# A change to a kernel

A Trainium2 kernel in raw Bass. Each change is traced through the code before it is run; then its result is given, and at the end why.

## The inputs

From the reference program:

~~~python
kernel_name = 'mk_conv_seq_d4_conv_nhwc512_r4_7338f1'
~~~

The reference program's inputs, by name, type and shape:

~~~text
x: float32 [8, 32, 32, 128]
L0_conv_gn_scale: float32 [128]
L0_conv_gn_bias: float32 [128]
L0_conv_w_qkv: float32 [128, 384]
L0_conv_w_out: float32 [128, 128]
L0_conv_b_out: float32 [128]
L1_conv_t: float32 [8]
L1_conv_gn_scale: float32 [128]
L1_conv_gn_bias: float32 [128]
L1_conv_w_qkv: float32 [128, 384]
L1_conv_b_qkv: float32 [384]
L1_conv_w_out: float32 [128, 128]
L1_conv_b_out: float32 [128]
L2_conv_ln_g: float32 [128]
L2_conv_ln_b: float32 [128]
L2_conv_Wq: float32 [128, 128]
L2_conv_bq: float32 [128]
L2_conv_Wk: float32 [128, 128]
L2_conv_bk: float32 [128]
L2_conv_Wv: float32 [128, 128]
L2_conv_bv: float32 [128]
L2_conv_Wp: float32 [128, 128]
L2_conv_bp: float32 [128]
L3_conv_gamma: float32 [128]
L3_conv_beta: float32 [128]
L3_conv_wq: float32 [128, 128]
L3_conv_bq: float32 [128]
L3_conv_wk: float32 [128, 128]
L3_conv_bk: float32 [128]
L3_conv_wv: float32 [128, 128]
L3_conv_bv: float32 [128]
L3_conv_wp: float32 [128, 128]
L3_conv_bp: float32 [128]
~~~

## The kernel

This version passes the check below. Parts that the changes do not touch are left out, as marked.

~~~python
from contextlib import ExitStack
import numpy as np
import concourse.bass as bass
from concourse import mybir
P = 128
IMAGES, TOKENS, CHANNELS = 8, 1024, 128
HEADS, HD = 8, 16
GROUP = 4
KT = TOKENS // P
HALF = TOKENS // 2
QT = KT // 2
LAYERS_WITH_HEADS = 2
HEAD_STAGES = [(0, 0), (0, 1)] + [s for i in range(IMAGES - 2) for s in ((1, i), (0, i + 2))] + [(1, 6), (1, 7)]
FULL_STAGES = [(2, 0), (2, 1)] + [s for i in range(IMAGES - 2) for s in ((3, i), (2, i + 2))] + [(3, 6), (3, 7)]
FULLS_AFTER = {4: 1, 6: 2, 8: 2, 10: 2, 12: 2, 14: 2, 15: 5}
ROUNDS_OF_STAGE = 4
STAGE_SLOTS = KT * ROUNDS_OF_STAGE
# ... lines 18 to 23 stand in the diff
HEAD_SCALE = float(HD) ** -0.5
FULL_SCALE = float(CHANNELS) ** -0.5
GN_EPS, LN_EPS = 1e-5, 1e-3
Q_PART = [0, 0, 1]
K_PART = [0, 1, 0]
PARTS = 2
PARTS_RING = 3
STACK = HD * len(Q_PART)
SHIFT = 2
SHIFTS = 2 * SHIFT
ROWS = P // 2
# ... lines 35 to 40 left out
NO_BANK = ("stats", "apply", "lnstats0", "lnstats1", "lnapply0", "lnapply1")
TAKEN_BY_ACT = ("in", "up", "back", "q", "k", "v")
PROJECTIONS = ("k0", "k1", "q0", "q1", "v0", "v1")
SPLIT = ("k0", "k1", "q0", "q1")
NORM = ("stats", "gn1", "gn2", "apply")
def half_of(name):
    return int(name[-1]) if name[-1] in "01" else 0
# ... lines 48 to 54 stand in the diff
        for g in range(len(HEAD_STAGES)):
            for s in range(STAGE_SLOTS):
                self.head_beat[g, s] = len(self.beats)
                self.beats.append(("head", STAGE_SLOTS * g + s))
            for _ in range(KT * FULLS_AFTER.get(g, 0)):
                self.full_beat[n] = len(self.beats)
                self.beats.append(("full", n))
                n += 1
        self.full_tiles = n
        self.full_index = {s: k for k, s in enumerate(FULL_STAGES)}
        self.head_index = {s: g for g, s in enumerate(HEAD_STAGES)}
# ... lines 66 to 77 stand in the diff
    def h(self, g, slot):
# ... lines 79 to 101 stand in the diff
                    self.put(at[n] + 2, ("read", g, n[0]))
            self.available[g] = at["q1"]
        return end
    def place_chunks(self):
# ... lines 106 to 150 stand in the diff
        ready = [0] * len(HEAD_STAGES)
        for g, b in self.available.items():
            slots = self.STACK_SLOTS
            while slots > 0:
# ... lines 155 to 166 stand in the diff
            while slots > 0 and due > 0:
# ... lines 168 to 176 stand in the diff
                to += 1
                span = time[to] - time[at]
                if (least[to] - done[at]) / span >= low:
                    if (least[to] - done[at]) / span > high:
                        to, slope = high_at, high
                        break
                    low, low_at = (least[to] - done[at]) / span, to
                if (most[to] - done[at]) / span <= high:
                    if (most[to] - done[at]) / span < low:
                        to, slope = low_at, low
                        break
                    high, high_at = (most[to] - done[at]) / span, to
            else:
                to, slope = low_at, low
# ... lines 191 to 202 stand in the diff
                order.append(("chunk", n, 0, i))
                if n in SPLIT:
                    order.append(("write", i, SPLIT.index(n)))
                if n in ("k1", "q1"):
# ... lines 207 to 273 stand in the diff
        self.gn, self.ln, self.roots, self.tile_nth = {}, {}, {}, {}
        self.pairs_before, pairs_held = {}, {}
# ... lines 276 to 282 stand in the diff
            if kind == "tile":
# ... lines 284 to 294 stand in the diff
            if kind == "chunk" and item[1] == "stats":
                self.gn[item[2:]] = len(self.gn)
            if kind == "chunk" and item[1] == "lnstats0":
                self.ln[item[2:]] = len(self.ln)
            if kind == "chunk" and item[1] in ("gn2", "lnstats1"):
                self.roots[item[2:]] = len(self.roots)
            if kind == "pair":
                half = item[1] % 2
            elif kind == "scores":
                half = item[1] % 2
            if kind in ("pair", "scores"):
                self.pairs_before[item], pairs_held[half] = pairs_held.get(half), item
        phase = []
        first = {}
        for b, (kind, n) in enumerate(self.beats):
            if kind == "head":
# ... lines 311 to 316 left out
        for b, (kind, n) in enumerate(self.beats):
            if kind == "head":
                at = self.prob[n]
                self.probs_before["exp", n] = probs_held.get(at)
                probs_held[at] = ("values", n)
            else:
                if n % 2 == 0:
                    at = 2 - n // 2 % 2
# ... lines 325 to 330 left out
        for item in self.order:
# ... lines 332 to 335 left out
        for item in self.order:
# ... lines 337 to 347 left out
def attention_blocks(nc, x, weights, vectors, averages, out):
    plan = Plan()
    with ExitStack() as ctx:
        def sb(name, shape, dt=F32):
            return ctx.enter_context(nc.sbuf_tensor(name, shape, dt))
        def psum(name, shape, dt=F32):
            return ctx.enter_context(nc.psum_tensor(name, shape, dt))
        def sem(name):
            return ctx.enter_context(nc.semaphore(name))
# ... lines 357 to 364 left out
        x0 = sb("x0", [P, 2, TOKENS])
        h1 = sb("h1", [P, 2, TOKENS])
        h = sb("h", [P, TOKENS])
        x2tok = sb("x2tok", [P, KT, CHANNELS])
        y2 = sb("y2", [P, 2, KT, CHANNELS])
        q_full = sb("q_full", [P, 2, TOKENS])
        k_full = sb("k_full", [P, 2, TOKENS])
        v_full = sb("v_full", [P, 2, KT, CHANNELS])
        whole = sb("whole", [P, 2, HALF])
        parts = sb("parts", [P, PARTS_RING, PARTS, HALF], F32R)
        q_stack = sb("q_stack", [P, 2 * HEAD_PAIRS * TOKENS], F32R)
        k_stack = sb("k_stack", [P, 2 * HEAD_PAIRS * TOKENS], F32R)
        v_heads = sb("v_heads", [P, 2, KT, HEADS, 2 * HD])
# ... lines 378 to 384 stand in the diff
        stats = sb("stats", [P, KT, nc.vector.BN_STATS_DIM])
        mv = sb("mv", [P, KT, 2])
        gmean = sb("gmean", [P, 1])
        dev = sb("dev", [P, 1])
        var_in = sb("var_in", [P, 1])
# ... lines 390 to 394 left out
        sum1 = sb("sum1", [P, SUMS])
        inv1 = sb("inv1", [P, SUMS])
        qs = q_stack[:, :].rearrange("p (i a h t) -> p i a h t", i=2, a=2, h=HEAD_PAIRS)
        ks = k_stack[:, :].rearrange("p (i a h t) -> p i a h t", i=2, a=2, h=HEAD_PAIRS)
        tmp_columns = tmp[:, :, :].rearrange("p j c -> p (j c)")
# ... lines 400 to 406 stand in the diff
        def w_of(layer, n):
            return w[:, (3 * layer + n) * P:(3 * layer + n + 1) * P]
        def w_out(layer, g=0):
            n = 12 + (2 * layer + g if layer < 2 else 2 + layer)
            return w[:, n * P:(n + 1) * P]
        def vec_of(layer, n):
            return vec[:, 5 * layer + n:5 * layer + n + 1]
        pairs = psum("pairs", [P, 2, 2, HALF])
        outs = psum("outs", [P, HALF])
        work = psum("work", [P, WORK_BANKS, HALF])
        scratch = {n: nc.dram_tensor(f"{n}_scratch", [PARTS, 2 * HEADS, HD, HALF], F32, kind="Internal").ap()
                   for n in "qk"}
# ... lines 419 to 424 stand in the diff
        value_bias = sem("value_bias")
        biases_ready = sem("biases_ready")
        image_loaded = [sem("image0_loaded"), sem("image1_loaded")]
        bank_full = sem("bank_full")
        taken_by = {n: sem(f"taken_by_{n}") for n in ("act", "dve")}
# ... lines 430 to 436 left out
        stacked = {n: sem(f"{n}_stacked") for n in "qk"}
# ... lines 438 to 447 left out
        o_scaled = sem("o_scaled")
        o_ready = sem("o_ready")
# ... lines 450 to 460 left out
        def taken(*chunk):
            item = chunk if chunk[0] == "shift" else ("chunk", *chunk)
            return taken_by[plan.taker(item)], plan.takes[item] + 1
        def bank_of(item):
            return work[:, plan.bank[item], :]
        def tiles_of(half):
            return slice(QT * half, QT * (half + 1))
        def columns_of(half):
            return slice(HALF * half, HALF * (half + 1))
        def heads_of(r):
            return GROUP // 2 * (r // 2 % 2), r % 2, r // ROUNDS_OF_STAGE % 2
        def h_of(layer, i):
            return h1[:, i % 2, :] if layer == 1 else h[:, :]
# ... lines 474 to 492 left out
        with nc.Block() as block:
            @block.sync
            def _(sp):
                def load(i):
                    if i >= 2:
                        sp.wait_ge(*tmp_free(("load", i)))
                    sp.dma_start(loaded_image(i), image_at(x, i)).then_inc(image_loaded[i % 2], 16)
                def write(g, c):
                    n, half, at = SPLIT[c][0], half_of(SPLIT[c]), (4 * g + c) % PARTS_RING
                    sp.wait_ge(parts_ready, 4 * g + c + 1)
                    if g > 0:
                        sp.wait_ge(stacked[n], 96 * g)
                    to = scratch[n][:, HEADS * half:HEADS * (half + 1), :, :]
                    sp.dma_start(to.rearrange("j h r t -> (h r) j t"), parts[:, at, :, :].bitcast(F32)
                                 ).then_inc(parts_out[at], 16)
                def read(g, n):
                    to, which, first = (ks, K_PART, 0) if n == "k" else (qs, Q_PART, 2)
                    if g == 0:
                        sp.wait_ge(ones_ready, 2)
                    if g >= 2:
                        sp.wait_ge(pair_full, 2 * STAGE_SLOTS * (g - 1))
                    for c in range(4 * g + first, 4 * g + first + 2):
                        sp.wait_ge(parts_out[c % PARTS_RING], 16 * (c // PARTS_RING + 1))
                    for j, part in enumerate(which):
                        for half in range(2):
                            at = ROWS * half + HD * j
# ... lines 519 to 521 left out
                def shift(r):
                    first, a, i = heads_of(r)
                    sp.wait_ge(*taken("shift", r))
                    for half in range(2):
                        for j in range(SHIFT):
                            at = ROWS * half + STACK + j
# ... lines 528 to 531 left out
                def store(m):
# ... lines 533 to 536 left out
                    tiles = slice(2 * (m % QT) - (0 if final else 2), 2 * (m % QT) + 2)
                    sp.wait_ge(f_y, m + 1)
                    sp.dma_start(image_at(out, i)[:, tiles, :], y2[:, i % 2, tiles, :]
                                 ).then_inc(y_stored[i % 2], 16)
                for item in plan.order:
                    kind = item[0]
                    if kind == "load":
                        load(item[1])
                    elif kind == "constants":
# ... lines 546 to 551 stand in the diff
                        read(*item[1:])
                    elif kind == "shift":
                        shift(item[1])
                    elif kind == "proj":
                        store(item[1])
                sp.wait_ge(y_stored[0], 16 * 2 * IMAGES // 2)
                sp.wait_ge(y_stored[1], 16 * (2 * (IMAGES // 2 - 1) + QT))
            @block.gpsimd
            def _(pool):
                def inverse_root(layer, i):
                    n = KT if layer == 2 else 1
                    if layer == 2:
                        pool.wait_ge(ln_step, LN_STEPS * plan.ln[layer, i] + 6)
                    else:
                        pool.wait_ge(*taken("gn2", layer, i))
                    nc.gpsimd.tensor_tensor(rstd[:, 0:n], var_eps[:, 0:n], minus_half[:, 0:n],
                                            ALU.pow).then_inc(rstd_ready, 1)
                def split(g, c):
                    n = 4 * g + c
                    pool.wait_ge(*taken(SPLIT[c], *HEAD_STAGES[g]))
                    nc.gpsimd.tensor_tensor(parts[:, n % PARTS_RING, 1, :], whole[:, n % 2, :],
# ... lines 573 to 581 stand in the diff
                        pool.wait_ge(ln_step, LN_STEPS * (plan.ln[layer, i] + 1))
                        to = x2tok[:, :, :]
                    else:
                        pool.wait_ge(*taken("up1", 3, i))
                        to = y2[:, i % 2, :, :]
                    if plan.full_index[layer, i] == 0:
                        pool.wait_ge(biases_ready, 1)
                    bias = obias_row[:, layer - 2, :].unsqueeze(1).to_broadcast([P, KT, CHANNELS])
                    nc.gpsimd.tensor_tensor(to, to, bias, ALU.add).then_inc(skip_ready, 1)
                for half in range(2):
                    first = ROWS * half + ROWS // 2
                    nc.gpsimd.memset(k_stack[first:first + ROWS // 2, :].bitcast(F32), 1.0).then_inc(ones_ready, 1)
# ... lines 594 to 608 left out
            def _(act):
                def chunk(item):
                    _, name, layer, i = item
                    kind, half = kind_of(name), half_of(name)
                    cols = columns_of(half)
# ... lines 614 to 619 left out
                    bank = bank_of(item)
                    by_token = bank.rearrange("p (j c) -> p j c", c=CHANNELS)
                    act.wait_ge(bank_full, plan.use[item] + 1)
                    if kind == "in":
                        last = nc.scalar.copy(x0[:, i % 2, cols], bank)
                    elif kind == "up" and layer == 2:
                        if half == 0 and i > 0:
                            act.wait_ge(*y_done(2, i - 1, QT))
                        last = nc.scalar.copy(x2tok[:, tiles_of(half), :], by_token)
                    elif kind == "up":
                        if half == 0 and tmp_free(("up", i)):
                            act.wait_ge(*tmp_free(("up", i)))
# ... lines 632 to 635 left out
                    elif kind == "v" and layer < LAYERS_WITH_HEADS:
                        to = v_heads[:, plan.head_index[layer, i] % 2, tiles_of(half), :, 0:HD]
                        last = nc.scalar.copy(to, by_token.rearrange("p j (h d) -> p j h d", h=HEADS))
                    elif kind == "v":
                        to = v_full[:, plan.full_index[layer, i] % 2, tiles_of(half), :]
                        last = nc.scalar.copy(to, by_token)
                    else:
# ... lines 643 to 646 left out
                        if layer < LAYERS_WITH_HEADS:
# ... lines 648 to 653 left out
                            to = parts[:, n % PARTS_RING, 0, :]
                        else:
                            to = (q_full if kind == "q" else k_full)[:, plan.full_index[layer, i] % 2, cols]
                        last = nc.scalar.activation(to, bank, ACT.Identity, bias=bias, scale=scale)
                    last.then_inc(taken_by["act"], 1)
                def shift(r):
                    act.wait_ge(bank_full, plan.use["shift", r] + 1)
# ... lines 661 to 688 left out
                def full_copy(n, half):
                    act.wait_ge(f_turned, plan.turn_nth["turn", n, half] + 1)
# ... lines 691 to 716 left out
            def _(dve):
                def chunk(item):
                    _, name, layer, i = item
                    kind, half = kind_of(name), half_of(name)
                    cols = columns_of(half)
# ... lines 722 to 725 left out
                    if kind == "stats":
                        dve.wait_ge(*taken({0: "in1", 1: "out1", 3: "up1"}[layer], 0 if layer == 1 else layer, i))
# ... lines 728 to 731 left out
                        nc.vector.bn_aggr(mv[:, 0, :], stats[:, 0:2, :]).then_inc(gn_step, 1)
                    elif kind == "gn1":
                        dve.wait_ge(bank_full, plan.use[item] + 1)
                        nc.vector.tensor_copy(gmean[:, :], bank_of(item)[:, 0:1]).then_inc(taken_by["dve"], 1)
                        dve.wait_ge(*taken(name, layer, i))
# ... lines 737 to 739 left out
                        nc.vector.scalar_tensor_tensor(var_in[:, :], dev[:, :], dev[:, :], mv[:, 0, 1:2],
                                                       ALU.mult, ALU.add).then_inc(gn_step, 1)
                    elif kind == "gn2":
                        dve.wait_ge(bank_full, plan.use[item] + 1)
# ... lines 744 to 757 left out
                    elif kind == "lnstats":
                        dve.wait_ge(*taken(f"up{half}", layer, i))
# ... lines 760 to 767 left out
                        nc.vector.tensor_scalar(var_eps[:, tiles_of(half)], mv[:, tiles_of(half), 1],
                                                LN_EPS, None, ALU.add).then_inc(ln_step, 1)
                    elif kind == "lnapply":
                        if half == 0:
                            dve.wait_ge(rstd_ready, plan.roots[layer, i] + 1)
                            if tmp_free(("ln", i)):
                                dve.wait_ge(*tmp_free(("ln", i)))
# ... lines 775 to 778 left out
                    elif kind == "out":
                        x_of = x0 if layer == 0 else h1
                        dve.wait_ge(bank_full, plan.use[item] + 1)
                        if (layer, i, half) == (0, 0, 0):
                            dve.wait_ge(biases_ready, 1)
                        nc.vector.scalar_tensor_tensor(x_of[:, i % 2, cols], bank_of(item),
                                                       obias[:, layer:layer + 1], x_of[:, i % 2, cols],
                                                       ALU.add, ALU.add).then_inc(taken_by["dve"], 1)
                def shift(r):
                    dve.wait_ge(shift_hi, r + 1)
                    nc.vector.tensor_tensor(shift_parts[:, r % 2, 1, :], bank_of(("shift", r))[0:TILES // 2, 0:P],
                                            shift_parts[:, r % 2, 0, :].bitcast(F32), ALU.subtract
                                            ).then_inc(taken_by["dve"], 1)
                def tile_maximum(r, n):
                    t = plan.tile_nth["tile", r, n]
                    dve.wait_ge(tile_full, t + 1)
                    column = TILES // 2 * (n % 2) + n // 2
                    nc.vector.tensor_reduce(part_max[:, r % 2, column:column + 1], bank_of(("tile", r, n)),
                                            AX_X, ALU.max, negate=True).then_inc(tile_max, 1)
                    if n == TILES - 1:
                        dve.wait_ge(tile_max, t + 1)
                        nc.vector.tensor_reduce(neg_max[:, r % 2, :],
                                                part_max[:, r % 2, :].rearrange("p (n a) -> p n a", a=2),
# ... lines 802 to 817 stand in the diff
                                            pairs[:, n % 2, :, :].rearrange("p a k -> p (a k)"),
                                            AX_X, ALU.max, negate=True).then_inc(f_max, 1)
                def full_inverse(n):
                    dve.wait_ge(f_exp, n + 1)
                    nc.vector.reciprocal(inv1[:, n % SUMS:n % SUMS + 1], sum1[:, n % SUMS:n % SUMS + 1]
                                         ).then_inc(f_inv, 1)
                def full_output(m):
# ... lines 825 to 827 left out
                    if m % QT == 0:
# ... lines 829 to 875 left out
            def _(pe):
                def wait_for_bank(item):
                    before = plan.before[item]
                    if before is None:
                        return
                    if before[0] == "tile":
                        pe.wait_ge(tile_max, plan.tile_nth[before] + 1)
                    elif before[0] == "turn":
                        pe.wait_ge(f_copied, plan.turn_nth[before] + 1)
                    elif before[0] == "shift":
                        pe.wait_ge(*taken(*before))
                    else:
                        pe.wait_ge(*taken(*before[1:]))
                def turn(bank, half, source):
                    for j in range(QT):
                        last = nc.tensor.transpose(bank[:, P * j:P * (j + 1)], source(QT * half + j), ident)
                    return last
                def chunk(item):
                    _, name, layer, i = item
# ... lines 895 to 902 stand in the diff
                    elif kind == "up" and layer == 2:
                        pe.wait_ge(*taken(f"out{half}", 1, i))
                        last = turn(bank, half, lambda j: h1[:, i % 2, P * j:P * (j + 1)])
                    elif kind == "up":
                        pe.wait_ge(*y_done(2, i, 2 * (half + 1)))
                        last = turn(bank, half, lambda j: y2[:, i % 2, j, :])
                    elif kind == "back":
                        pe.wait_ge(ln_step, LN_STEPS * plan.ln[layer, i] + 7 + half)
                        last = turn(bank, half, lambda j: tmp[:, j, :])
                    elif kind == "gn1":
                        pe.wait_ge(gn_step, GN_STEPS * plan.gn[layer, i] + 3)
                        last = nc.tensor.matmul(bank[:, 0:1], group_avg[layer], mv[:, 0, 0:1],
                                                start=True, stop=True)
                    elif kind == "gn2":
                        pe.wait_ge(gn_step, GN_STEPS * plan.gn[layer, i] + 5)
                        last = nc.tensor.matmul(bank[:, 0:1], group_avg[layer], var_in[:, :],
                                                start=True, stop=True)
                    elif kind in ("q", "k", "v"):
                        if layer == 2:
                            pe.wait_ge(*taken(f"back{half}", 2, i))
                        else:
                            pe.wait_ge(h_ready, plan.gn[layer, i] + 1)
# ... lines 925 to 944 stand in the diff
                    nc.tensor.transpose(bank_of(("shift", r))[0:TILES // 2, 0:P], neg_max[:, r % 2, :], ident
                                        ).then_inc(bank_full, 1)
                def score_tile(r, n):
                    first, a, i = heads_of(r)
                    heads, t, keys, half = first + n // (2 * KT), n // 4 % QT, n // 2 % 2, n % 2
                    rows = slice(ROWS * half, ROWS * half + STACK)
                    if n == 0 and r % ROUNDS_OF_STAGE == 0:
                        for name in "kq":
                            pe.wait_ge(stacked[name], 96 * (r // ROUNDS_OF_STAGE + 1))
                    wait_for_bank(("tile", r, n))
                    nc.tensor.matmul(bank_of(("tile", r, n)), qs[rows, i, a, heads, P * t:P * (t + 1)],
                                     ks[rows, i, keys, heads, :], start=True, stop=True).then_inc(tile_full, 1)
                def wait_for_pairs(item):
                    before = plan.pairs_before[item]
                    if before is None:
# ... lines 960 to 964 left out
                def pair(t):
                    u, n = t // 2, t % 2
                    r, key = u // KT, u % KT
                    first, a, i = heads_of(r)
                    if key == 0 and n == 0:
                        pe.wait_ge(shift_in[r % 2], 16 * SHIFTS * (r // 2 + 1))
                    wait_for_pairs(("pair", t))
                    for half in range(2):
                        rows = slice(ROWS * half, ROWS * half + STACK + SHIFT)
# ... lines 974 to 984 left out
                def values(u):
                    r, key = u // KT, u % KT
                    first, a, i = heads_of(r)
# ... lines 988 to 999 left out
                def full_scores(n):
                    k, layer, i = full_stage(n)
                    if n % KT == 0:
                        pe.wait_ge(*taken("q1", layer, i))
                    wait_for_pairs(("scores", n))
# ... lines 1005 to 1009 left out
                def full_turn(n, half):
                    pe.wait_ge(f_exp, n + 1)
                    wait_for_bank(("turn", n, half))
                    turn(bank_of(("turn", n, half)), half, lambda j: p_full[:, n % 2, P * j:P * (j + 1)]
                         ).then_inc(f_turned, 1)
                def full_values(m, k):
                    at, layer, i = full_stage(2 * m)
                    if k == 0:
                        pe.wait_ge(*taken("v1", layer, i))
                        wait_for_outs(plan.outs_before["pv", m])
                    if k % QT == 0:
                        pe.wait_ge(f_copied, 4 * m + 3 + k // QT)
                    last = nc.tensor.matmul(outs[:, 0:2 * P], v_full[:, at % 2, k, :],
# ... lines 1023 to 1025 left out
                def full_projection(m):
                    k, layer, i = full_stage(2 * m)
                    pe.wait_ge(f_out, m + 1)
                    for j in range(2):
                        last = nc.tensor.matmul(outs[:, P * j:P * (j + 1)], o_full[:, m % 2, P * j:P * (j + 1)],
                                                w_out(layer), start=True, stop=True)
                    last.then_inc(f_proj, 1)
# ... lines 1033 to 1038 stand in the diff
                        to = outs[:, P * (n + 1):P * (n + 2)]
                        nc.tensor.matmul(to, bias_columns[:, n, :], w_out(2 + n), start=True, stop=False)
                        last = nc.tensor.matmul(to, bias_columns[:, 2 + n, :], ident, start=False, stop=True)
                    last.then_inc(value_bias, 1)
# ... lines 1043 to 1049 stand in the diff
                    elif kind == "tile":
                        score_tile(*item[1:])
                    elif kind == "shift":
                        shift(item[1])
                    elif kind == "pair":
                        pair(item[1])
                    elif kind == "values":
                        values(item[1])
                    elif kind == "scores":
                        full_scores(item[1])
                    elif kind == "turn":
                        full_turn(*item[1:])
                    elif kind == "pv":
                        full_values(*item[1:])
                    elif kind == "proj":
                        full_projection(item[1])
def kernel(**inputs):
# ... lines 1067 to 1074 left out
    def padded(w):
        n = w.shape[1]
        rows = np.zeros((HEADS, 2 * HD, n), w.dtype)
# ... lines 1078 to 1081 left out
    weights = np.concatenate([
# ... lines 1083 to 1108 left out
~~~

## The check

Each version is built for the chip and then run in the instruction-level simulator with its race detector on. The run must end, and the outputs must be finite and agree with the reference within bounds. A version can fail by a data race, a semaphore race, a deadlock, NaN or inf, wrong values, a read of memory that it has not written, or a refusal by the build. The simulator fills memory that was never written with NaN and refuses most reads of bytes that still belong to an earlier tile.

## Change 1, to the kernel above

~~~diff
--- before.py
+++ after.py
@@ -18,6 +18,7 @@
 ROUNDS = ROUNDS_OF_STAGE * len(HEAD_STAGES)
 SLOTS = KT * ROUNDS
 TILES = GROUP * KT
+PAIRS = TILES // 2
 PROB_RING = 3
 WORK_BANKS = 3
 SUMS = 8
@@ -48,7 +49,7 @@
 def kind_of(name):
     return name if name in ("gn1", "gn2") else name.rstrip("01")
 class Plan:
-    FIRST_TILES = 40
+    FIRST_PAIRS = 20
     def __init__(self):
         self.beats, self.head_beat, self.full_beat = [], {}, {}
         n = 0
@@ -66,12 +67,12 @@
         self.extra, self.available = {}, {}
         self.place_chunks()
         self.tiles = self.place_tiles()
-        self.tiles[-1] = [(n // TILES, n % TILES) for n in range(self.FIRST_TILES)]
         self.shifted = set()
         self.order = self.first()
         for b in range(len(self.beats)):
             self.order += self.beat(b)
-        self.order += self.full_end(self.full_tiles - 1, True)
+        m = self.full_tiles // 2 - 1
+        self.order += [*[("pv", m, k) for k in range(KT)], ("proj", m)]
         self.count()
     def put(self, beat, *items):
         self.extra.setdefault(beat, []).extend(items)
@@ -79,23 +80,23 @@
         return self.head_beat[g, 0] + slot
     def f(self, k, t):
         return self.full_beat[KT * k] + t
-    def chain(self, beat, layer, image, names):
+    def chain(self, beat, layer, image, names, step=1):
         for n in names:
             for m in n.split("+"):
-                self.put(beat, ("chunk", m, layer, image))
-            beat += 1
+                if step == 2:
+                    self.put(beat, ("piece", m, layer, image))
+                self.put(beat + step - 1, ("chunk", m, layer, image))
+            beat += step
         return beat
-    def project(self, beat, layer, image, names):
-        end = self.chain(beat, layer, image, names)
+    def project(self, beat, layer, image, names, step=1):
+        end = self.chain(beat, layer, image, names, step)
         if layer < LAYERS_WITH_HEADS:
             g = self.head_index[layer, image]
-            kinds = [m for n in names for m in n.split("+")]
             at = {}
-            b = beat
             for n in names:
                 for m in n.split("+"):
-                    at[m] = b
-                b += 1
+                    at[m] = beat + step - 1
+                beat += step
             for c, n in enumerate(SPLIT):
                 self.put(at[n] + 1, ("write", g, c))
                 if c % 2:
@@ -106,45 +107,47 @@
         h, f, put = self.h, self.f, self.put
         one = list(PROJECTIONS)
         two = ["k0+k1+q0+q1", "v0+v1"]
+        ln = ["up0", "up1", "lnstats0", "lnstats1", "lnapply0", "lnapply1", "back0", "back1"]
+        ln_fast = ["up0+up1", "lnstats0+lnstats1", "lnapply0+lnapply1", "back0+back1"]
+        last = IMAGES - 1
         for i in range(IMAGES):
             g0, g1 = self.head_index[0, i], self.head_index[1, i]
+            k2, k3 = self.full_index[2, i], self.full_index[3, i]
             if i >= 2:
-                before = g0 - 2
-                at = h(before, {2: 16, 3: 21, 4: 21}.get(i, 10))
+                at = h(g0 - 2, {2: 16, 3: 23, 4: 18}.get(i, 14))
                 put(at - 3, ("load", i))
-                self.chain(at, 0, i, ["in0", "in1", *NORM])
-                self.project(h(g0 - 1, 1), 0, i, one)
-            put(h(g0, 28), ("chunk", "out0", 0, i))
-            put(h(g0 + 1, 4), ("chunk", "out1", 0, i))
-            late = i == 0 or i == IMAGES - 1
-            self.chain(h(g0 + 1, 5 if late else 7), 1, i, NORM)
+                at = self.chain(at, 0, i, ["in0", "in1", "stats", "gn1", "gn2"])
+                self.chain(at + (1 if i == 4 else 0), 0, i, ["apply"])
+                self.project(h(g0 - 1, 1), 0, i, one, 1 if i < 4 else 2)
+            self.chain(h(g0, 28), 0, i, ["out0"])
+            self.chain(h(g0 + 1, 4), 0, i, ["out1"])
+            late = i in (0, last)
+            self.chain(h(g0 + 1, 5 if i == 0 else 7), 1, i, NORM)
             if late:
-                self.project(h(g1 - 1, 9), 1, i, one)
+                self.project(h(g1 - 1, 9 if i == 0 else 11), 1, i, one, 1 if i == 0 else 2)
             elif g1 - 2 in FULLS_AFTER:
-                self.project(h(g1 - 1, 0) - (KT if FULLS_AFTER[g1 - 2] == 1 else 2 * KT) + 3, 1, i,
-                             ["k0", "k1", "q0", "q1", "v0+v1"])
+                self.project(h(g1 - 1, 0) - KT * FULLS_AFTER[g1 - 2] + 3, 1, i, ["k0", "k1", "q0", "q1", "v0+v1"])
             else:
                 self.project(h(g1 - 1, 1), 1, i, one)
-            put(h(g1, 28), ("chunk", "out0", 1, i))
-            k2, k3 = self.full_index[2, i], self.full_index[3, i]
-            ln = ["up0", "up1", "lnstats0", "lnstats1", "lnapply0", "lnapply1", "back0", "back1"]
-            ln_fast = ["up0+up1", "lnstats0+lnstats1", "lnapply0+lnapply1", "back0+back1"]
+            self.chain(h(g1, 28), 1, i, ["out0"])
+            if i == 0:
+                self.chain(h(g1 + 1, 4), 1, i, ["out1"])
+            else:
+                put(h(g1, 31) + 1, ("chunk", "out1", 1, i))
             if i < 2:
-                put(h(g1 + 1, 4) if i == 0 else h(g1 + 1, 0) - KT, ("chunk", "out1", 1, i))
                 end = self.chain(h(2 * i + 3, 6 if i == 0 else 1), 2, i, ln)
-                self.project(end + 1, 2, i, one)
-            elif i < IMAGES - 1:
-                put(f(k2 - 2, 0), ("chunk", "out1", 1, i))
+                self.project(end + 1, 2, i, one, 2)
+            elif i < last:
                 self.chain(f(k2 - 1, 1), 2, i, ln_fast)
-                self.project(h(2 * i + 3, 1), 2, i, one)
+                self.project(h(2 * i + 3, 1), 2, i, one, 2)
             else:
-                put(f(k2 - 2, 0), ("chunk", "out1", 1, i))
                 self.project(self.chain(f(k2 - 1, 1), 2, i, ln_fast), 2, i, two)
             up = ["up0", "up1", *NORM]
-            if i < IMAGES - 3:
-                self.project(self.chain(h(2 * i + 6, 11), 3, i, up) + 1, 3, i, one)
-            elif i == IMAGES - 3:
-                self.project(self.chain(h(15, 9), 3, i, up) + 1, 3, i, one)
+            if i < last - 2:
+                at = h(2 * i + 6, 1 if 2 * i + 6 == 14 else 13)
+                self.project(self.chain(at, 3, i, up), 3, i, one, 2)
+            elif i == last - 2:
+                self.project(self.chain(h(15, 13), 3, i, up), 3, i, one, 2)
             else:
                 self.project(self.chain(f(k3 - 1, 1), 3, i, ["up0+up1", "stats", "gn1+gn2", "apply"]), 3, i, two)
     def place_tiles(self):
@@ -155,12 +158,12 @@
                 slots -= 1 if self.beats[b][0] == "head" else 2
                 b += 1
             ready[g] = b
-        tiles = [(r, n) for r in range(ROUNDS) for n in range(TILES)]
+        pairs = [(r, n) for r in range(ROUNDS) for n in range(PAIRS)]
         ends = len(self.beats)
-        time, most, least = [0.0], [self.FIRST_TILES], [self.FIRST_TILES]
+        time, most, least = [0.0], [self.FIRST_PAIRS], [self.FIRST_PAIRS]
         for b, (kind, _) in enumerate(self.beats):
             time.append(time[-1] + (1.0 if kind == "head" else self.FULL_BEAT_WEIGHT))
-            most.append(TILES * ROUNDS_OF_STAGE * sum(r <= b for r in ready))
+            most.append(PAIRS * ROUNDS_OF_STAGE * sum(r <= b for r in ready))
             least.append(0)
         for r in range(1, ROUNDS):
             due, slots = self.head_beat[r // ROUNDS_OF_STAGE, KT * (r % ROUNDS_OF_STAGE)], self.DUE_BEFORE
@@ -168,9 +171,9 @@
                 due -= 1
                 slots -= 1.0 if self.beats[due][0] == "head" else self.FULL_BEAT_WEIGHT
             for b in range(max(due, ready[r // ROUNDS_OF_STAGE] + 5), ends + 1):
-                least[b] = max(least[b], TILES * (r + 1))
+                least[b] = max(least[b], PAIRS * (r + 1))
         least = [min(low, high) for low, high in zip(least, most)]
-        done, at = [float(self.FIRST_TILES)], 0
+        done, at = [float(self.FIRST_PAIRS)], 0
         while at < ends:
             low, high, low_at, high_at, to = -1.0, 1e9, at, at, at
             while to < ends and low <= high:
@@ -191,12 +194,14 @@
             done += [done[at] + slope * (time[b] - time[at]) for b in range(at + 1, to + 1)]
             at = to
         counts = [int(d + 1e-6) for d in done]
-        return {b: tiles[counts[b]:counts[b + 1]] for b in range(ends)}
+        at = {b: pairs[counts[b]:counts[b + 1]] for b in range(ends)}
+        at[-1] = pairs[:self.FIRST_PAIRS]
+        return at
     STACK_SLOTS = 15
     FULL_BEAT_WEIGHT = 1.6
     DUE_BEFORE = 5
     def first(self):
-        order = [("load", 0), ("constants",), ("load", 1)]
+        order = [("load", 0), ("constants",), ("load", 1), ("merge",)]
         for i in range(2):
             order += [("chunk", n, 0, i) for n in ("in0", "in1", *NORM)]
             for n in PROJECTIONS:
@@ -207,67 +212,78 @@
                     order.append(("read", i, n[0]))
             if i == 0:
                 order.append(("biases",))
-        return order + self.with_shift(-1)
-    def with_shift(self, b):
-        order = []
+        return order + sum(self.tile_pairs(-1), [])
+    def tile_pairs(self, b):
+        groups = []
         for r, n in self.tiles.get(b, []):
-            order.append(("tile", r, n))
-            if n == 2 and r > 0 and ("shift", r - 1) not in self.shifted:
-                order.append(("shift", r - 1))
-                self.shifted.add(order[-1])
+            groups.append([("tile", r, 2 * n), ("tile", r, 2 * n + 1)])
+            if n == 1 and r > 0 and ("shift", r - 1) not in self.shifted:
+                groups[-1].append(("shift", r - 1))
+                self.shifted.add(groups[-1][-1])
         for r, n in self.tiles.get(b - 1, [])[-1:]:
-            if n == TILES - 1 and ("shift", r) not in self.shifted:
-                order.append(("shift", r))
-                self.shifted.add(order[-1])
-        return order
+            if n == PAIRS - 1 and ("shift", r) not in self.shifted:
+                groups[:1] = [(groups[0] if groups else []) + [("shift", r)]]
+                self.shifted.add(("shift", r))
+        return groups
     def beat(self, b):
         kind, n = self.beats[b]
-        tiles, extra = self.with_shift(b), self.extra.get(b, [])
-        before = self.beats[b - 1][0] if b else None
-        after = self.beats[b + 1] if b + 1 < len(self.beats) else (None, None)
+        groups, extra = self.tile_pairs(b), self.extra.get(b, [])
+        kinds = [self.beats[a][0] if 0 <= a < len(self.beats) else None for a in range(b - 2, b + 3)]
+        def take(count):
+            taken = sum(groups[:count], [])
+            del groups[:count]
+            return taken
         if kind == "head":
             r, s = n // KT, n % KT
-            order = [] if before == "full" else [("pair", 2 * n)]
-            order += tiles[0:2]
-            if before != "full":
+            first, second = kinds[1] == "full", kinds[0] == "full" and kinds[1] == "head"
+            own = not first and not second
+            order = [("pair", 2 * n)] if own else []
+            order += take(1)
+            middle = [e for e in extra if self.on_tensor_engine(e)][:1]
+            order += middle
+            if own:
                 order.append(("pair", 2 * n + 1))
-            if before == "full":
+            if first:
                 order.append(("proj", self.beats[b - 1][1] // 2))
             elif n > 0:
                 order.append(("values", n - 1))
                 if s == 0:
                     order.append(("outputs", r - 1))
-            if s == 3 and r > 0 and not self.follows_full(n - 3):
+            if s == 3 and r % 4 in (3, 0) and r > 0 and not self.follows_full(n - 3):
                 order.append(("back", r - 1))
-            order += tiles[2:] + extra
-            if after[0] == "full":
-                m = after[1]
-                order += [("scores", m), ("values", n), ("outputs", r), ("scores", m + 1), ("back", r)]
+            order += take(len(groups)) + [e for e in extra if e not in middle]
+            if kinds[3] == "full":
+                m = self.beats[b + 1][1]
+                order += [("scores", m), ("values", n), ("outputs", r), ("scores", m + 1)]
+                groups.extend(self.tile_pairs(b + 1))
+                order += take(len(groups) - 1) + [("back", r)] + take(1)
             return order
-        last = after[0] != "full"
-        near = last or b + 2 >= len(self.beats) or self.beats[b + 2][0] != "full"
-        order = [("turn", n, 0), ("turn", n, 1), *tiles[0:1]]
-        if not near:
+        if kinds[1] == "head":
+            groups = []
+        order = [("turn", n, 0), ("turn", n, 1)]
+        m = n // 2
+        if n % 2 and kinds[0] == "full":
+            order.append(("proj", m - 1))
+        order += take(1)
+        if kinds[4] == "full":
             order.append(("scores", n + 2))
-        elif b + 2 < len(self.beats):
-            u = after[1] if last else self.beats[b + 2][1]
-            order.append(("pair", 2 * u + (1 if last else 0)))
-        order += tiles[1:3]
-        m = n // 2
-        if n % 2 == 0 and before == "full":
+        elif "head" in kinds[3:]:
+            u = self.beats[b + (1 if kinds[3] == "head" else 2)][1]
+            order.append(("pair", 2 * u + (1 if kinds[3] == "head" else 0)))
+        order += take(1)
+        if n % 2 == 0 and kinds[1] == "full":
             order += [("pv", m - 1, k) for k in range(KT)]
-        elif n % 2 and self.beats[b - 2][0] == "full":
-            order.insert(2, ("proj", m - 1))
-        order += tiles[3:] + extra
-        if last and after[0] is not None:
-            order += self.full_end(n, False)
+        order += take(len(groups)) + extra
+        if kinds[3] == "head":
+            u = self.beats[b + 2][1]
+            order += [("pv", m, k) for k in range(QT)] + [("pair", 2 * u)]
+            order += [("pv", m, k) for k in range(QT, KT)] + [("pair", 2 * u + 1)]
         return order
+    def on_tensor_engine(self, item):
+        return item[0] == "piece" or item[0] == "chunk" and item[1] not in NO_BANK
     def follows_full(self, u):
         b = self.head_beat[u // STAGE_SLOTS, u % STAGE_SLOTS]
         return b > 0 and self.beats[b - 1][0] == "full"
-    def full_end(self, n, end):
-        m = n // 2
-        return [*[("pv", m, k) for k in range(KT)], *([("proj", m)] if end else [])]
     def count(self):
         self.bank, self.before, held, n = {}, {}, {}, 0
         self.use, self.takes, self.chunks = {}, {}, []
@@ -276,7 +292,7 @@
         self.probs_before, probs_held = {}, {}
         self.outs_before, outs_held = {}, None
         self.tmp_before, tmp_held = {}, None
-        turns = 0
+        half_done = set()
         self.turn_nth = {}
         for item in self.order:
             kind = item[0]
@@ -284,11 +300,18 @@
                 self.tile_nth[item] = len(self.tile_nth)
             if kind == "turn":
                 self.turn_nth[item] = len(self.turn_nth)
-            if kind in ("tile", "turn", "shift") or kind == "chunk" and item[1] not in NO_BANK:
+            if kind == "chunk" and ("piece", *item[1:]) in self.bank:
+                self.bank[item] = self.bank["piece", *item[1:]]
+                half_done.remove(self.bank[item])
+            elif kind in ("tile", "turn", "shift", "piece") or kind == "chunk" and item[1] not in NO_BANK:
+                while n % WORK_BANKS in half_done:
+                    n += 1
                 bank = n % WORK_BANKS
                 n += 1
+                if kind == "piece":
+                    half_done.add(bank)
                 self.bank[item], self.before[item] = bank, held.get(bank)
-                held[bank] = item
+                held[bank] = ("chunk", *item[1:]) if kind == "piece" else item
             if kind == "shift" or kind == "chunk" and item[1] not in NO_BANK:
                 self.use[item] = len(self.use)
                 self.takes[item] = sum(self.taker(c) == self.taker(item) for c in self.takes)
@@ -378,7 +401,8 @@
         probs = sb("probs", [P, PROB_RING, GROUP, HALF])
         o_turn = sb("o_turn", [P, 2, HALF // 32, 32])
         o_inv = sb("o_inv", [P, 2, HALF // 32])
-        oT = sb("oT", [P, 2, TOKENS])
+        o_both = sb("o_both", [P, 2, HALF // 32, 32])
+        oT = sb("oT", [P, TOKENS])
         part_max = sb("part_max", [P, 2, TILES])
         neg_max = sb("neg_max", [P, 2, TILES // 2])
         shift_parts = sb("shift_parts", [TILES // 2, 2, SHIFT, P], F32R)
@@ -400,7 +424,7 @@
         p_full = probs[:, 0, :, :].rearrange("p (n a) k -> p n (a k)", n=2)
         pT_full = [probs[:, 2 - n, :, :].rearrange("p g k -> p (g k)").rearrange("p (k q) -> p k q", k=KT)
                    for n in range(2)]
-        o_full = oT[:, 0, 0:HALF].rearrange("p (n q) -> p n q", n=2)
+        o_full = oT[:, 0:HALF].rearrange("p (n q) -> p n q", n=2)
         bias_columns = probs[:, 0, :, 0:P]
         ident = avg[:, 2 * P:3 * P]
         group_avg = {0: avg[:, 0:P], 1: avg[:, P:2 * P], 3: avg[:, P:2 * P]}
@@ -419,6 +443,7 @@
         averages_loaded = sem("averages_loaded")
         vectors_loaded = sem("vectors_loaded")
         weights_loaded = sem("weights_loaded")
+        weights_merged = sem("weights_merged")
         qbias_ready = sem("qbias_ready")
         ones_ready = sem("ones_ready")
         columns_ready = sem("columns_ready")
@@ -546,6 +571,14 @@
                         sp.dma_start(avg[:, :], averages).then_inc(averages_loaded, 16)
                         sp.dma_start(vec[:, :], vectors).then_inc(vectors_loaded, 16)
                         sp.dma_start(w[:, :], weights).then_inc(weights_loaded, 16)
+                    elif kind == "merge":
+                        sp.wait_ge(weights_loaded, 16)
+                        columns = slice(12 * P, 16 * P)
+                        for n in range(GROUP):
+                            rows = slice(2 * HD * n, 2 * HD * n + HD)
+                            to = w[2 * HD * n + HD:2 * HD * (n + 1), columns].rearrange("r (l g c) -> r l g c", l=2, g=2)
+                            both = weights[rows, columns].rearrange("r (l g c) -> r l g c", l=2, g=2)
+                            sp.dma_start(to[:, :, 0, :], both[:, :, 1, :]).then_inc(weights_merged, 16)
                     elif kind == "write":
                         write(*item[1:])
                     elif kind == "read":
@@ -573,9 +606,12 @@
                                             parts[:, n % PARTS_RING, 0, :].bitcast(F32), ALU.subtract
                                             ).then_inc(parts_ready, 1)
                 def scale_outputs(r):
+                    g, half = r // 2 % 2, r % 2
                     pool.wait_ge(o_inverse, r + 1)
-                    inv = o_inv[:, r % 2, :].unsqueeze(2).to_broadcast([P, HALF // 32, 32])
-                    nc.gpsimd.tensor_tensor(o_turn[:, r % 2, :, :], o_turn[:, r % 2, :, :], inv,
+                    if r >= ROUNDS_OF_STAGE:
+                        pool.wait_ge(o_ready, 2 * (r // ROUNDS_OF_STAGE - 1) + half + 1)
+                    inv = o_inv[:, r % 2, :].unsqueeze(2).to_broadcast([P, HALF // 32, HD])
+                    nc.gpsimd.tensor_tensor(o_both[:, half, :, HD * g:HD * (g + 1)], o_turn[:, r % 2, :, 0:HD], inv,
                                             ALU.mult).then_inc(o_scaled, 1)
                 def add_bias(layer, i):
                     if layer == 2:
@@ -802,16 +838,16 @@
                                                 AX_X, ALU.min).then_inc(max_ready, 1)
                 def turn_outputs(r):
                     dve.wait_ge(pv_done, KT * (r + 1))
+                    if r >= 2:
+                        dve.wait_ge(o_scaled, r - 1)
                     nc.vector.transpose(o_turn[:, r % 2, :, :].rearrange("p b c -> p (b c)"), outs[:, :]
                                         ).then_inc(o_turned, 1)
                     dve.wait_ge(o_turned, r + 1)
-                    if r >= 2:
-                        dve.wait_ge(o_scaled, r - 1)
                     nc.vector.reciprocal(o_inv[:, r % 2, :], o_turn[:, r % 2, :, HD]).then_inc(o_inverse, 1)
                 def turn_back(r):
                     dve.wait_ge(o_scaled, r + 1)
-                    nc.vector.transpose(oT[:, r // 2 % 2, columns_of(r % 2)],
-                                        o_turn[:, r % 2, :, :].rearrange("p b c -> p (b c)")).then_inc(o_ready, 1)
+                    nc.vector.transpose(oT[:, columns_of(r % 2)],
+                                        o_both[:, r % 2, :, :].rearrange("p b c -> p (b c)")).then_inc(o_ready, 1)
                 def full_max(n):
                     dve.wait_ge(f_scores, n + 1)
                     nc.vector.tensor_reduce(neg_max1[:, n % SUMS:n % SUMS + 1],
@@ -895,8 +931,23 @@
                     if name in NO_BANK:
                         return
                     kind, half = kind_of(name), half_of(name)
-                    cols, bank = columns_of(half), bank_of(item)
-                    wait_for_bank(item)
+                    bank = bank_of(item)
+                    piece, split = item[0] == "piece", ("piece", name, layer, i) in plan.bank
+                    steps = range(0, 2) if piece else range(2, QT) if split else range(QT)
+                    if piece or not split:
+                        wait_for_bank(item)
+                    def columns(j, weight, source):
+                        if not split:
+                            if j > 0:
+                                return last
+                            at, width = 0, HALF
+                        elif j % 2:
+                            return last
+                        else:
+                            at, width = P * j, 2 * P
+                        return nc.tensor.matmul(bank[:, at:at + width], weight,
+                                                source[:, HALF * half + at:HALF * half + at + width],
+                                                start=True, stop=True)
                     if kind == "in":
                         pe.wait_ge(image_loaded[i % 2], 16 * (i // 2 + 1))
                         last = turn(bank, half, lambda j: loaded_image(i)[:, j, :])
@@ -925,20 +976,22 @@
                         if (layer, i) == (0, 0):
                             pe.wait_ge(weights_loaded, 16)
                         if kind == "v":
-                            for j in range(QT):
+                            for j in steps:
                                 t = QT * half + j
                                 last = nc.tensor.matmul(bank[:, P * j:P * (j + 1)],
                                                         h_of(layer, i)[:, P * t:P * (t + 1)], w_of(layer, 2),
                                                         start=True, stop=True)
                         else:
-                            last = nc.tensor.matmul(bank, w_of(layer, "qk".index(kind)), h_of(layer, i)[:, cols],
-                                                    start=True, stop=True)
+                            last = None
+                            for j in steps:
+                                last = columns(j, w_of(layer, "qk".index(kind)), h_of(layer, i))
                     elif kind == "out":
-                        pe.wait_ge(o_ready, ROUNDS_OF_STAGE * plan.head_index[layer, i] + 2 + half + 1)
-                        for g in range(2):
-                            last = nc.tensor.matmul(bank, w_out(layer, g), oT[:, g, cols],
-                                                    start=g == 0, stop=g == 1)
-                    last.then_inc(bank_full, 1)
+                        pe.wait_ge(weights_merged, 16 * GROUP)
+                        pe.wait_ge(o_ready, 2 * plan.head_index[layer, i] + half + 1)
+                        for j in steps:
+                            last = columns(j, w_out(layer), oT)
+                    if not piece:
+                        last.then_inc(bank_full, 1)
                 def shift(r):
                     wait_for_bank(("shift", r))
                     pe.wait_ge(max_ready, r + 1)
@@ -1033,6 +1086,7 @@
                 def biases():
                     pe.wait_ge(vectors_loaded, 16)
                     pe.wait_ge(columns_ready, 4)
+                    pe.wait_ge(weights_merged, 16 * GROUP)
                     for g in range(2):
                         nc.tensor.matmul(outs[:, 0:1], w_out(1, g), vec[:, 20 + g:21 + g], start=g == 0, stop=g == 1)
                     for n in range(2):
@@ -1043,7 +1097,7 @@
                 pe.wait_ge(averages_loaded, 16)
                 for item in plan.order:
                     kind = item[0]
-                    if kind == "chunk":
+                    if kind in ("chunk", "piece"):
                         chunk(item)
                     elif kind == "biases":
                         biases()
~~~

### Trace

1. The hunks, in order.
- `PAIRS = 16`; `FIRST_PAIRS = 20` replaces `FIRST_TILES = 40`.
- `Plan.__init__`: the tail of `order` is written inline.
- `chain`/`project` gain `step`; `step == 2` puts a `"piece"` one beat before its `"chunk"`.
- `place_chunks`: new beats for loads, norms, projections.
- `place_tiles`: counts pairs instead of tiles.
- `first`: adds `("merge",)`; `tile_pairs` replaces `with_shift`.
- `beat`: new order; `back` only for `r % 4 in (3, 0)`; pairs issued ahead of a head run.
- `count`: a piece holds its `work` bank until its chunk.
- SBUF: `o_both` added, `oT` shrinks to `[P, TOKENS]`, `o_full` follows.
- Semaphore `weights_merged`; four SP DMAs into `w`.
- Pool `scale_outputs` writes `o_both`, with a new `o_ready` wait.
- DVE `turn_outputs` moves the `o_scaled` wait up; `turn_back` reads `o_both`.
- PE `chunk`: pieces, `columns`, one out matmul; `biases` waits for the merge.

2. Space. `o_both` adds 2·16·32·4 = 4096 bytes per partition and `oT` drops from 8192 to 4096. The net change is zero.

3. The merge DMAs. For n = 0..3 the destination is `w[32n+16 : 32n+32]`, columns of (l, g=0), that is blocks 12 and 14. The source is `weights[32n : 32n+16]`, g=1, blocks 13 and 15. Both sides are [16, 2, 128] with a contiguous last dim and partitions from dim 0. Does the merge overwrite data still landing? `sp.wait_ge(weights_loaded, 16)` closes that. The readers wait for `16 * GROUP` = 64, the full sum of four DMAs. The Trainium skill, page "DMA: Bandwidth & Descriptors", states that only the full count means the data landed and warns about partial waits on a shared semaphore; 64 is the full count. Other readers of `w` use blocks 0..11, 16 and 17, which the merge does not touch.

4. Merged projection, values. `scale_outputs(r)` has g = r//2 % 2 and half = r % 2, and writes columns 16g..16g+15 of each 32-block. After the 32×32 transpose, partition 32n+16g+d holds head n of group g. `w_out(layer)` with g = 0 is block 12+2·layer: rows 32n..32n+15 are group 0, and rows 32n+16.. now hold group 1. The layouts agree. Both halves of `o_both[:, half]` are written (r = half and r = half+2) before the back of rounds 2 and 3.

5. `biases`. It still runs `matmul(outs[:, 0:1], w_out(1, g), vec[:, 20 + g:21 + g])` for g = 0, 1. Block 14 now has nonzero rows 32n+16..32n+31. The sum is unchanged only if `vec[:, 20]` is zero on those rows. The host packing (`padded`, `np.zeros((HEADS, 2 * HD, n))`) is partly left out; the printed part shows zero padding only in general form.

6. `back` placement. In a head beat, `s == 3 and r % 4 in (3, 0)` backs r−1, so rounds 2 and 3 of a stage. Where a full run follows a stage, `("back", r)` has r = 4g+3, and the next stage skips its own through `follows_full`. That gives two backs per stage, so `o_ready` counts 2g+1 and 2g+2. PE waits `2 * head_index + half + 1`, which matches. `out0` sits at slot 28 and back(round 2) at slot 27. `out1` at `h(g0 + 1, 4)` follows slot 3 of the next stage or the earlier back. For `put(h(g1, 31) + 1, "out1", 1, i)` with i ≥ 1, the stages g1 = 4, 6, …, 14, 15 are all in `FULLS_AFTER`, so the back lies in beat `h(g1, 31)`. The last stage, 15, is also followed by fulls. No back is missing.

7. Pool against `turn_back` on `o_both`. For r = 4: half 0 waits `o_ready >= 1`, the back of round 2, placed at slot 27 of stage 0. For r = 5: `o_ready >= 2`, the back of round 3, placed by slot 3 of stage 1. `outputs` 4 comes at slot 8 and `outputs` 5 at slot 16, both later. For r = 63: 2·14+1+1 = 30, the back of round 59. Each wait names the last reader of that half, and there is no cycle.

8. `o_turn` reuse. `turn_outputs(r)` waits `o_scaled >= r - 1`, the scale of r−2, before the transpose overwrites `o_turn[:, r % 2]`. Pool is now the last reader, and that wait covers it. `turn_back(r)` waits `o_scaled >= r + 1`, which counts both scales of that half.

9. `oT` overwrite against PE reads. `turn_back` has no wait on the previous stage's out matmul. It needs a chain: PE out chunk, a later PE `values` raising `pv_done`, then DVE. back(4g+2) follows `turn_outputs(4g+2)`, which waited `pv_done` of a `values` issued long after `out0` of stage g−1 (slot 28). back(4g+3) follows `values` at slot 31 of stage g, after `out1` of stage g−1 (slot 4 of stage g, or earlier). The Trainium skill, page "TensorE: Matmul & The Clock Gate", states that matmuls start and end in program order, so the chain holds.

10. `o_full` alias. It was `oT[:, 0, 0:HALF]` and is now `oT[:, 0:HALF]`, the region back(4g+2) writes and `out0` reads. Full runs lie between stages. `out0` at slot 28 precedes the `pv` of the following run, whose completion gates the `o_full` write; the lines of that write are left out. The `proj` of the last m is issued in the first head beat, far before back at slot 27. `out1` reads columns 512..1023, outside `o_full`.

11. Pieces and banks. A piece takes a bank, waits `wait_for_bank`, and marks `half_done`; its chunk reuses the bank and alone increments `bank_full`. With `split`, j = 0 writes columns 0..255 and j = 2 writes 256..511; each has `start=True`, which clears bits and not data, and nothing accumulates. `held[bank]` names the chunk, so the next user waits `taken`. With step 2, piece k1 at beat+2 follows chunk k0 at beat+1, so one chain holds one bank. Could three banks be held and the `while` spin? Two step-2 chains in stage g: layer 0 at slots 1..12, or layer 2 at slots 1..12 of stage 2i+3, which is also layer 0's stage g0−1 for image i+2 (g0 = 2i+3 gives g0−1 = 2i+2). The stages differ in parity. Layer 3 starts at slot 19. At most two are held.

12. `last` in `columns`. For `out`, `last` is a local of `chunk`, read only at j > 0, after j = 0 set it. Non-split `up`, `back`, `in` never get pieces. No unbound name arises.

13. Shared `h`. Layers 0, 2, 3 share `h`. In stage 2i+6 for i = 4 (stage 14), layer 3's apply falls at slot 6 and projects in slots 7..18; no layer 0 image remains there. In stage 8 (i = 1), layer 0 image 5 (g0 = 9) projects at slots 1..12, and layer 3's apply lands at slot 18. In stage 7, layer 2 image 2 projects at slots 1..12, and layer 0 image 5 applies at slot 14+5 = 19. The uses do not overlap in order; the waits in the `apply` lines are left out.

14. Pairs ahead. The full run's last two beats issue pairs 2u, 2u+1 of the first head beat and both pairs of the second; `own` is false for those two beats, so each pair is issued once. The second beat's pairs precede `values` of the first; the `probs` ring waits in the exp code are left out. In the beat before a full run, `tile_pairs(b + 1)` is consumed and the full beat sets `groups = []`; the repeated call adds no second `shift`, since `shifted` holds it.

15. Weighing. No printed line shows a certain fault. The possible ones are a schedule cycle or race around the early pairs (step 14) and the bias sum (step 5), both resting on omitted lines. The riskiest new access is Pool's write to `o_both`, closed by `pool.wait_ge(o_ready, 2 * (r // ROUNDS_OF_STAGE - 1) + half + 1)`. The forecast is a pass.

Verdict before the run: it passes the check (chance of passing: 62 in 100).

### Result

The version passed the check.

## Why change 1 passed

A near version deadlocked:

~~~text
DeadlockException: Deadlock detected!
simulate(): machine quiescent with 14 timeline(s) still parked — deadlock:
  Core 0: DVE waits for PE, PE waits for DVE.
  Core 0: DVE is stuck at I-6353 (TensorReduce, kernel.py:827): tile_full (Sem125) is 168 and must be >= 169. PE I-13064 (Matmult, kernel.py:1003) would add 1, but PE is stuck at it; 1879 more instructions would add to it.
  Core 0: PE is stuck at I-13064 (Matmult, kernel.py:1003): taken_by_dve (Sem113) is 9 and must be >= 10. DVE I-6358 (TensorScalarPtr, kernel.py:815) would add 1, but comes 3 instructions after I-6353, where DVE is stuck; 134 more instructions would add to it.
[cut]
~~~

From that version to this one:

~~~diff
--- before.py
+++ after.py
@@ -120,6 +120,6 @@
                 self.chain(at + (1 if i == 4 else 0), 0, i, ["apply"])
                 self.project(h(g0 - 1, 1), 0, i, one, 1 if i < 4 else 2)
-            self.chain(h(g0, 28), 0, i, ["out0"], 2)
-            self.chain(h(g0 + 1, 4), 0, i, ["out1"], 1 if i == 0 else 2)
+            self.chain(h(g0, 28), 0, i, ["out0"])
+            self.chain(h(g0 + 1, 4), 0, i, ["out1"])
             late = i in (0, last)
             self.chain(h(g0 + 1, 5 if i == 0 else 7), 1, i, NORM)
@@ -130,7 +130,7 @@
             else:
                 self.project(h(g1 - 1, 1), 1, i, one)
-            self.chain(h(g1, 28), 1, i, ["out0"], 2)
+            self.chain(h(g1, 28), 1, i, ["out0"])
             if i == 0:
-                self.chain(h(g1 + 1, 4), 1, i, ["out1"], 2)
+                self.chain(h(g1 + 1, 4), 1, i, ["out1"])
             else:
                 put(h(g1, 31) + 1, ("chunk", "out1", 1, i))
@@ -293,5 +293,5 @@
         self.outs_before, outs_held = {}, None
         self.tmp_before, tmp_held = {}, None
-        turns = 0
+        half_done = set()
         self.turn_nth = {}
         for item in self.order:
@@ -303,7 +303,12 @@
             if kind == "chunk" and ("piece", *item[1:]) in self.bank:
                 self.bank[item] = self.bank["piece", *item[1:]]
+                half_done.remove(self.bank[item])
             elif kind in ("tile", "turn", "shift", "piece") or kind == "chunk" and item[1] not in NO_BANK:
+                while n % WORK_BANKS in half_done:
+                    n += 1
                 bank = n % WORK_BANKS
                 n += 1
+                if kind == "piece":
+                    half_done.add(bank)
                 self.bank[item], self.before[item] = bank, held.get(bank)
                 held[bank] = ("chunk", *item[1:]) if kind == "piece" else item
~~~

The weak place is a `work` bank shared by a `"piece"` and its `"chunk"` one beat later. `count` sets `held[bank] = ("chunk", *item[1:])` at the piece, so the bank's next user waits in `wait_for_bank` for that chunk to be taken. The rule comes from the code: that user must stand after the chunk in PE's order. With `WORK_BANKS = 3`, the third allocation after the piece returns to its bank. `while n % WORK_BANKS in half_done: n += 1` skips the bank until `half_done.remove(self.bank[item])`.

The near version lacked the skip and split `out0` with step 2. PE's I-13064 adds to `tile_full`, so it is a score tile, waiting for `taken_by_dve >= 10`. That increment, I-6358, comes from line 815, twelve lines above the tile `tensor_reduce` at line 827; in the printed code that is the `scalar_tensor_tensor` of `out`, and by the count it is the first one, `out0` for layer 0, image 0. Four `gn1`/`gn2` takes plus shifts 0..4 (168 = 5·32 + 8) give 9; `taker` is not printed. DVE stands earlier, at I-6353, waiting for that very tile, which closes the cycle.

This version also leaves `out` unsplit. The q/k/v pieces remain and depend on the skip; no run of either edit alone is shown. The pass is a simulator result only.

On a chip. No chip run of this version is shown, and a pass in the simulator leaves that open.

The trace in hindsight. Step 11 held the deciding lines but tested only whether the `while` spins, not the cycle the skip prevents; step 15 ranked `o_both` as riskiest instead.

False in step 11:
- "which is also layer 0's stage g0−1": that stage is 2i+2, not 2i+3.
- "layer 2 at slots 1..12": images 0 and 1 use slots 15..26 and 10..21.
- "Layer 3 starts at slot 19": slot 7 in stage 14, overlapping layer 1 image 7 (slots 11..22), which makes two held banks.

Steps 5, 10, 13 and 14 rested on left-out lines. The pass settles, in the simulator, the bias sum and the early pairs.

To carry over. When a matmul group is split across beats while PSUM banks are handed out round-robin, check that no item issued between the two halves receives that bank, since it would wait for a reader that needs the later half.
